# A change to a kernel

A Trainium2 kernel in raw Bass. Each change is traced through the code before it is run; then its result is given, and at the end why.

## The inputs

From the reference program:

~~~python
kernel_name = 'mk_vit_tower_d1_tok_img768_r4_dd4955'
~~~

The reference program's inputs, by name, type and shape:

~~~text
x: float32 [64, 3, 112, 112]
L0_tok_ln_gamma: float32 [3840]
L0_tok_ln_beta: float32 [3840]
L0_tok_W: float32 [3840, 192]
L0_tok_b: float32 [192]
L0_attn_w_attn: float32 [192, 576]
L0_attn_b_attn: float32 [576]
L0_attn_w_proj: float32 [192, 192]
L0_attn_b_proj: float32 [192]
L0_ffn_Ws: float32 [192, 8]
L0_ffn_bs: float32 [8]
L0_ffn_W1: float32 [8, 192, 768]
L0_ffn_b1: float32 [8, 768]
L0_ffn_W2: float32 [8, 768, 192]
L0_ffn_b2: float32 [8, 192]
~~~

## The kernel

This version passes the check below. Parts that the changes do not touch are left out, as marked.

~~~python
from collections import namedtuple
from contextlib import ExitStack
import concourse.bass as bass
from concourse import mybir
from concourse.alu_op_type import AluOpType as ALU
F32 = mybir.dt.float32
BF16 = mybir.dt.bfloat16
I32 = mybir.dt.int32
U32 = mybir.dt.uint32
ACT = mybir.ActivationFunctionType
AX = mybir.AxisListType.X
IMAGES, CH, SIDE, PATCH = 64, 3, 112, 16
GRID = SIDE // PATCH
SEQ = GRID * GRID
TOKENS = IMAGES * SEQ
DIM = 192
HALF = DIM // 2
HEADS, DH = 12, 16
HG = HEADS // 2
EXPERTS, FFN = 8, 768
# ... lines 21 to 23 left out
PAIRS = IMAGES // 2
SLOT = 64
PAIR_TOKENS = 2 * SEQ
# ... lines 27 to 29 left out
BLOCKS = -(-TOKENS // 128)
# ... lines 31 to 33 left out
TILE = 128
TILES = (TOKENS + EXPERTS * (TILE - 1)) // TILE
FT = FFN // 128
FH = FT // 2
EXT = DIM + EXPERTS
EMBED_ROW = EXT + 2 * VROW
# ... lines 40 to 48 stand in the diff
    pixels = []
# ... lines 50 to 55 left out
    place, multiplicity, base = {}, [], 0
# ... lines 57 to 65 left out
KROWS = len(MULTIPLICITY)
# ... lines 67 to 70 left out
def _columns(n):
    global _at
# ... lines 73 to 87 stand in the diff
C_MINUS = _columns(1)
C_WIDTH = _at
def at_least(eng, sem, value):
    if not isinstance(value, int) or value > 0:
        eng.wait_ge(sem, value)
FIRST_BLOCK = Step(0, 0, 0, 0, 0, 0, 0)
def is_first(step):
    return isinstance(step.n, int) and step.n == 0
def last_block(p):
    return min(BLOCKS - 1, (p * PAIR_TOKENS + SPAN - 1) // 128)
ALONE = min(p for p in range(PAIRS) if last_block(p + 3) == BLOCKS - 1)
# ... lines 99 to 103 left out
def moving_tiles(j, u):
    def at(k):
# ... lines 106 to 108 left out
def attention_steps(block_body, pair_body):
    pair = -1
    for block in range(-3, BLOCKS + 2):
        block_body(fixed_steps(block, BLOCKS))
# ... lines 113 to 121 stand in the diff
    for i in range(TILES - 5, TILES + 1):
        body(fixed_steps(i, TILES))
def build(nc, consts, xcol, wtok, gamma_beta, tok_b, wqkv, bqkv, wproj, bproj, wrouter, brouter, w1, b1, w2, b2, out):
    assert PAIRS % 4 == 0 and TILES % 8 == 0 and BLOCKS > W2_PARTS
    with ExitStack() as ctx:
        def sb(name, shape, dt=F32):
            return ctx.enter_context(nc.sbuf_tensor(name, shape, dt))
        def bank(name):
            return ctx.enter_context(nc.psum_tensor(name, [128, 512], F32))
        def sem(name):
# ... lines 132 to 137 stand in the diff
        gb = sb("gb", [KROWS, 2, CHUNKS, SHIFTS])
# ... lines 139 to 178 left out
        smx = sb("smx", [128, HEADS])
# ... lines 180 to 186 left out
        logits = sb("logits", [128, PAIRS, EXPERTS])
        s_ps = ctx.enter_context(nc.psum_tensor("s_ps", [128, 2 * 512], F32))
        s_bank = [s_ps[:, i * 512:(i + 1) * 512] for i in range(2)]
        p0_ps, p1_ps, o_ps, j_ps, y0_ps, y1_ps = (
            bank(n) for n in ("p0_ps", "p1_ps", "o_ps", "j_ps", "y0_ps", "y1_ps"))
        pt_ps, pj_ps = (p0_ps, p1_ps), j_ps[:, 0:EXT]
        y_ps, t1_ps, qk_ps, v_ps = (y0_ps, y1_ps), j_ps[:, 256:512], p0_ps, p1_ps
        c1_ps, c0_ps, fold_ps = s_bank[0], s_bank[1], o_ps
        ws_sum, wp_ws = fold_ps[0:HALF, 400:400 + EXPERTS], fold_ps[:, 416:416 + 2 * EXPERTS].rearrange("p (k e) -> p k e", k=2)
        r_mx = sb("r_mx", [128, PAIRS])
# ... lines 197 to 244 stand in the diff
        def tile_buffer(width):
# ... lines 246 to 250 left out
        yb = tile_buffer(DIM)
        res = [tile_buffer(DIM) for i in range(2)]
        gT = sb("gT", [128, 2, 128])
        g_at = [sb(f"g_at{i}", [128, 1], U32) for i in range(8)]
        s_at = [sb(f"s_at{i}", [128, 1], U32) for i in range(2)]
# ... lines 256 to 268 left out
        sq_done, sqr_done, tok_mm = sem("sq_done"), sem("sqr_done"), sem("tok_mm")
# ... lines 270 to 278 left out
        s_mm, smax, ssub, exp_done, den_done, rden_done, p_done, pt_mm, pt_sb = (
            sem("s_mm"), sem("smax"), sem("ssub"), sem("exp_done"), sem("den_done"), sem("rden_done"),
            sem("p_done"), sem("pt_mm"), sem("pt_sb"))
        pv_mm, oT_done, pj_mm = sem("pv_mm"), sem("oT_done"), sem("pj_mm")
        h1_done, bn2_done, mv2_done, ve2_done, rs2_done, lscaled_done, lg_done = (
            sem("h1_done"), sem("bn2_done"), sem("mv2_done"), sem("ve2_done"), sem("rs2_done"),
# ... lines 285 to 295 stand in the diff
        gt_mm, gT_done, up_mm, gelu_done, down_mm = (
            sem("gt_mm"), sem("gT_done"), sem("up_mm"), sem("gelu_done"), sem("down_mm"))
        yb_done, res_done = sem("yb_done"), sem("res_done")
        g_at_done, s_at_done = sem("g_at_done"), sem("s_at_done")
        res_out = [sem(f"res_out{i}") for i in range(2)]
# ... lines 301 to 312 stand in the diff
            sp.dma_start(gb[:], gamma_beta).then_inc(gb_in, 16)
            for c in range(CHUNKS):
                sp.dma_start(wt_in[:, c, 0], wtok[:, c, 0]).then_inc(wt_in_sem[c], 16)
                sp.dma_start(wt_in[0:LOAD_SHIFTED, c, 1:], wtok[0:LOAD_SHIFTED, c, 1:]).then_inc(wt_in_sem[c], 16)
            def load_x(b):
                at_least(sp, tok_mm, b.n - 3)
                at_least(sp, sq_done, b.n - 3)
                src = xcol[bass.ds(b.n, 1)].rearrange("a k c t -> (a k) c t")
# ... lines 321 to 333 left out
            def load_second_layer(b):
# ... lines 335 to 341 left out
                sp.dma_start(w2_sb[:].rearrange("k e f d -> k (e f d)")[:, part],
                             w2.rearrange("k e f d -> k (e f d)")[:, part]).then_inc(w2_in, 16)
            def block_body(block):
# ... lines 345 to 355 stand in the diff
            def load_embedding(p):
                at_least(sp, h1_done, p.n - 3)
                for a in range(2):
                    sp.dma_start(hin[p.ring][a * SLOT:a * SLOT + SEQ, :],
                                 embed_dram[bass.ds(p.n * PAIR_TOKENS + a * SEQ, SEQ), 0:EXT]).then_inc(hin_in[p.ring], 16)
# ... lines 361 to 375 left out
            def body(pair):
                if p := pair(0):
                    load_values(p)
                if p := pair(-1):
                    load_embedding(p)
# ... lines 381 to 394 stand in the diff
                sp.wait_ge(res_out[i], 16 * (TILES // 2))
        @block.tensor
        def _(pe):
# ... lines 398 to 548 left out
            def project(p):
# ... lines 550 to 555 left out
                for k in range(2):
                    kr = HALF + 1 - k
# ... lines 558 to 592 stand in the diff
                pe.wait_ge(xg_done, t.n + 1)
                at_least(pe, gT_done, t.n)
                pe.transpose(t3_ps[:, 0:128], xg[t.par][:, 0:128], ident)
                pe.transpose(t3_ps[0:DIM - 128, 128:256], xg[t.par][:, 128:DIM], ident).then_inc(gt_mm, 1)
            def up(t):
# ... lines 598 to 605 left out
                for i in range(FH):
                    for hb in range(2):
                        r = slice(hb * 64, hb * 64 + 64)
                        mm = pe.matmul(h_ps[t.par][hb][:, i * TILE:(i + 1) * TILE],
                                       w1s[t.par][r, FFN + i * 128:FFN + (i + 1) * 128], gT[r, 1, :],
                                       start=False, stop=True, skip_group_check=True)
# ... lines 612 to 618 stand in the diff
                        pe.wait_ge(gelu_done, 2 * t.n + 1 + f // FH)
                    mm = pe.matmul(out_ps[t.par][:, 0:DIM], hT[t.par][:, f, :],
                                   w2_sb[:, bass.ds(e, 1), f, :].rearrange("p e d -> p (e d)"),
                                   start=(f == 0), stop=(f == FT - 1))
                mm.then_inc(down_mm, 1)
# ... lines 624 to 637 stand in the diff
            act.wait_ge(gb_in, 16)
            for c in range(CHUNKS):
                if c == 1:
                    act.dma_start(cst[:], consts).then_inc(consts_in, 16)
# ... lines 642 to 691 left out
            def copy_mixed(p):
                act.wait_ge(pv_mm, p.n + 1)
                at_least(act, pj_mm, p.n)
                def tokens_of(x):
                    return x.rearrange("k (h a t) -> k h a t", h=2, a=2)[:, :, :, 0:SEQ]
# ... lines 697 to 702 stand in the diff
                if b := block(-1):
# ... lines 704 to 708 left out
            def body(pair):
# ... lines 710 to 713 left out
                if p := pair(0):
# ... lines 715 to 726 stand in the diff
                    for i in range(FH):
                        f = hb * FH + i
                        ins = act.activation(hT[t.par][:, f, :], h_ps[t.par][hb][:, i * TILE:(i + 1) * TILE], ACT.Gelu,
                                             bias=b1_sb[:, bass.ds(e * FT + f, 1)])
                    ins.then_inc(gelu_done, 1)
# ... lines 732 to 740 stand in the diff
                pads = pool.memset(x[:], 0.0)
# ... lines 742 to 768 left out
            def block_body(block):
                if b := block(0):
                    token_deviation(b)
                    pool.wait_ge(mv1_done, b.n + 1)
                    pool.tensor_tensor(minus1[:], mv1[:, 0:1], cst[:, C_MINUS], ALU.mult).then_inc(minus_done, 1)
                    inverse_deviation(mv1[:, 1:2], ve1[:], rs1[b.par][:], b.n, mv1_done, ve1_done, rs1_done)
                    pool.wait_ge(rs1_done, b.n + 1)
                    pool.wait_ge(minus_done, b.n + 1)
# ... lines 777 to 782 stand in the diff
                                   ALU.mult).then_inc(lscaled_done, 1)
                pool.wait_ge(lscaled_done, p.n + 1)
                pool.tensor_tensor(logits[:, bass.ds(p.n, 1), :].rearrange("p a e -> p (a e)"), lscaled[:], brouter_sb[:], ALU.add)\
                    .then_inc(lg_done, 1)
            def body(pair):
                if p := pair(1):
                    mask_k(p)
                if p := pair(-4):
                    inverse_deviation(row[p.ring][:, VAR:VAR + 1], ve2[:], row[p.ring][:, RSTD:RSTD + 1], p.n,
                                      mv2_done, ve2_done, rs2_done)
# ... lines 793 to 808 stand in the diff
                                        bass.IndirectOffsetOnAxis(ap=g_at[t.slot][:, 0:1], axis=0))\
                    .then_inc(g_in[t.slot], 16)
            def scatter(t):
# ... lines 812 to 818 stand in the diff
                                        res[t.par], None, bounds_check=TOKENS - 1, oob_is_err=False)\
                    .then_inc(res_out[t.par], 16)
            def tile_body(tile):
                if t := tile(5):
                    gather(t)
                if t := tile(-1):
# ... lines 825 to 831 stand in the diff
            dve.memset(one1[:], 1.0)
# ... lines 833 to 835 left out
# ... lines 836 to 842 stand in the diff
            dve.wait_ge(gb_in, 16)
            step = 0
# ... lines 845 to 864 left out
            dve.tensor_scalar(c1[:], c1_ps[:, 0:DIM], cst[:, C_MEAN], None, ALU.mult).then_inc(c1_sb, 1)
            dve.wait_ge(c1_sb, 1)
# ... lines 867 to 877 stand in the diff
                                  mx.unsqueeze(3).to_broadcast([128, 2, HG, SEQ]), ALU.subtract).then_inc(ssub, 1)
            def sum_exps(p):
                dve.wait_ge(exp_done, p.n + 1)
                dve.tensor_reduce(den[:], pr[p.n % 3][:, :, 0:SEQ], AX, ALU.add).then_inc(den_done, 1)
# ... lines 882 to 933 left out
            def block_body(block):
# ... lines 935 to 938 left out
                if b := block(0):
# ... lines 940 to 942 left out
                    if isinstance(b.n, int) and b.n == 4:
# ... lines 944 to 1046 stand in the diff
                x = g[t.slot]
                dve.tensor_scalar(xg[t.par], x[:, 0:DIM], x[:, MEAN:MEAN + 1], x[:, RSTD:RSTD + 1], ALU.subtract, ALU.mult)\
# ... lines 1049 to 1055 left out
                last.then_inc(gT_done, 1)
# ... lines 1057 to 1099 stand in the diff
    c[:, C_MINUS] = -1.0
# ... lines 1101 to 1119 left out
        at = 0
# ... lines 1121 to 1161 left out
~~~

## The check

Each version is built for the chip and then run in the instruction-level simulator with its race detector on. The run must end, and the outputs must be finite and agree with the reference within bounds. A version can fail by a data race, a semaphore race, a deadlock, NaN or inf, wrong values, a read of memory that it has not written, or a refusal by the build. The simulator fills memory that was never written with NaN and refuses most reads of bytes that still belong to an earlier tile.

## Change 1, to the kernel above

~~~diff
--- before.py
+++ after.py
@@ -40,9 +40,13 @@
 MEAN, VAR, RSTD, ROW = EXT, EXT + 1, EXT + 2, EXT + 4
 QKV = 3 * DIM + EXPERTS
 W2_PARTS = 24
-VALUES = 5
-INDEX, PROB = slice(0, 2), slice(2, 5)
-EARLY = PAIRS - 4
+MORE = TILES - EXPERTS
+REGION = -(-TOKENS // TILE) * TILE
+SORTED = EXPERTS * REGION
+ID, PROB = 0, 1
+ENDS = (4, 8, 12, 16, 20, 24, 26, 28, 29, 30, 31, 32)
+GROUPS = tuple(zip((0,) + ENDS, ENDS))
+LATE = 28
 SKIP = 8192
 Step = namedtuple("Step", "n half par quad ring oct slot")
 def window():
@@ -73,15 +77,19 @@
     _at += n
     return slice(_at - n, _at)
 C_IDENT = _columns(128)
-C_IOTA = _columns(128)
 C_BEFORE = _columns(128)
+C_ORDER = _columns(MORE)
+C_AHEAD = _columns(MORE)
+C_BASE = _columns(EXPERTS)
+C_START = _columns(EXPERTS)
+C_NEXT = _columns(EXPERTS)
+C_EXPERT = _columns(EXPERTS)
+C_LAST = _columns(1)
 C_PARITY = _columns(2)
 C_FIRST = _columns(EXPERTS)
-C_PAIR = _columns(PAIRS)
+C_ROWID = _columns(PAIRS)
 C_MEAN = _columns(1)
 C_VALID = _columns(1)
-C_JUNK = _columns(1)
-C_TOKEN = _columns(1)
 C_PICK = _columns(1)
 C_POWER = _columns(1)
 C_EPS = _columns(1)
@@ -113,9 +121,23 @@
         while pair < PAIRS + 4 and (block == BLOCKS + 1 or last_block(pair + 1) + 2 <= block):
             pair_body(fixed_steps(pair, PAIRS))
             pair += 1
-def tiles_loop(eng, body):
+def group_at(step, lag):
+    return next((n for n, (_, end) in enumerate(GROUPS) if end <= LATE and end - 1 + lag == step), None)
+def late_group_at(step, lag):
+    return next((n for n, (_, end) in enumerate(GROUPS) if end > LATE and end - 1 + lag == step), None)
+def group_of(p):
+    return next(n for n, (_, end) in enumerate(GROUPS) if p < end)
+def scatter_order():
+    order, at = {}, 0
+    for step in range(PAIRS + 4):
+        placed = [end for _, end in GROUPS if end - 1 + (7 if end <= LATE else 6) < step]
+        order[step] = range(at, min(at + (1 if step < PAIRS - 7 else 2), max(placed, default=0)))
+        at = max(at, order[step].stop)
+    return order, at
+def tiles_loop(eng, body, table_ready):
     for i in range(-2, 3):
         body(fixed_steps(i, TILES))
+    eng.wait_ge(table_ready, 1)
     with eng.Fori(0, (TILES - 8) // 8) as j:
         for u in range(8):
             body(moving_tiles(j, u))
@@ -132,6 +154,7 @@
             return ctx.enter_context(nc.semaphore(name))
         embed_dram = nc.dram_tensor("token_embed", [TOKENS, EMBED_ROW], F32, kind="Internal").ap()
         rows_dram = nc.dram_tensor("token_rows", [TOKENS, ROW], F32, kind="Internal").ap()
+        sorted_dram = nc.dram_tensor("sorted_tokens", [SORTED + TILE, 2], F32, kind="Internal").ap()
         out_rows = out.rearrange("b s d -> (b s) d")
         cst = sb("cst", [128, C_WIDTH])
         ident = cst[:, C_IDENT]
@@ -197,48 +220,39 @@
         r_sh = sb("r_sh", [128, PAIRS, EXPERTS])
         r_ex = sb("r_ex", [128, PAIRS, EXPERTS])
         r_den = sb("r_den", [128, PAIRS])
-        r_prob = sb("r_prob", [128, PAIRS])
         r_eq = sb("r_eq", [128, PAIRS, EXPERTS])
         r_w = sb("r_w", [128, PAIRS, EXPERTS])
         r_wm = sb("r_wm", [128, PAIRS])
         r_ohb = sb("r_ohb", [128, PAIRS, EXPERTS], BF16)
+        r_total = sb("r_total", [128, len(GROUPS), EXPERTS])
+        r_sums = sb("r_sums", [128, len(GROUPS) + 1, EXPERTS], BF16)
         before_b = sb("before_b", [128, 128], BF16)
         valid_b = sb("valid_b", [128, 128], BF16)
-        iota_b = sb("iota_b", [128, 128], BF16)
-        one1 = sb("one1", [128, EXPERTS * PAIRS])
-        r_cum = sb("r_cum", [128, EXPERTS, PAIRS])
-        r_prev = sb("r_prev", [128, EXPERTS])
+        one1 = sb("one1", [128, EXPERTS])
+        r_off = sb("r_off", [128, PAIRS, EXPERTS])
+        r_pos4 = sb("r_pos4", [128, PAIRS, EXPERTS])
+        r_posf = sb("r_posf", [128, PAIRS])
+        sorted_at = sb("sorted_at", [128, PAIRS], U32)
+        named = sb("named", [128, PAIRS, 2])
+        pick = sb("pick", [128, TILES, 2])
+        blank = sb("blank", [128, SORTED // TILE + 1, 2])
+        base = sb("base", [128, MORE], I32)
         r_cnt = sb("r_cnt", [128, EXPERTS], I32)
         r_nti = sb("r_nti", [128, EXPERTS], I32)
         r_nt = sb("r_nt", [128, EXPERTS])
-        r_end = sb("r_end", [128, EXPERTS])
-        r_start = sb("r_start", [128, EXPERTS])
-        r_base = sb("r_base", [128, EXPERTS])
-        r_off = sb("r_off", [128, PAIRS, EXPERTS])
-        r_off2 = sb("r_off2", [128, PAIRS, EXPERTS])
-        r_pos4 = sb("r_pos4", [128, PAIRS, EXPERTS])
-        r_posf = sb("r_posf", [128, PAIRS])
-        r_pos = sb("r_pos", [128, PAIRS], I32)
-        r_modi = sb("r_modi", [128, PAIRS], I32)
-        r_divi = sb("r_divi", [128, PAIRS], I32)
-        r_mod = sb("r_mod", [128, PAIRS], BF16)
-        r_div = sb("r_div", [128, PAIRS], BF16)
-        r_ends = sb("r_ends", [128, TILES, EXPERTS])
-        r_eidf = sb("r_eidf", [128, TILES])
+        r_end = sb("r_end", [128, EXPERTS + 1])
+        r_from = sb("r_from", [128, 2, EXPERTS + 1])
+        r_step_up = sb("r_step_up", [128, 2, EXPERTS])
+        r_after = sb("r_after", [128, MORE, EXPERTS])
+        r_eidf = sb("r_eidf", [128, MORE])
         eid = sb("eid", [128, TILES], I32)
-        vals = sb("vals", [128, PAIRS, VALUES], BF16)
-        r_res = sb("r_res", [128, PAIRS])
-        r_res2 = sb("r_res2", [128, PAIRS])
-        slot_oh = sb("slot_oh", [128, PAIRS, 128], BF16)
-        tile_oh = sb("tile_oh", [128, PAIRS, TILES], BF16)
-        tile_v = sb("tile_v", [128, PAIRS, VALUES, TILES], BF16)
-        got = sb("got", [128, VALUES, TILES])
-        g_idx = sb("g_idx", [128, TILES])
-        g_empty = sb("g_empty", [128, TILES])
-        g_p12 = sb("g_p12", [128, TILES])
-        prob = sb("prob", [128, TILES])
-        gather_at = sb("gather_at", [128, TILES], U32)
-        scatter_at = sb("scatter_at", [128, TILES], U32)
+        r_pick = sb("r_pick", [128, 2, MORE, EXPERTS])
+        r_picked = sb("r_picked", [128, 2, MORE])
+        r_row = sb("r_row", [128, MORE])
+        r_in = sb("r_in", [128, MORE])
+        r_more = sb("r_more", [128, MORE])
+        gelu_table = sb("gelu_table", [128, 1])
+        rank_ps, count_ps = s_bank[0][:, HG * SEQ:HG * SEQ + 4 * EXPERTS], o_ps[:, 256:256 + EXPERTS]
         w1s = [x_mem[:, 2 * i:2 * i + 2].rearrange("k a f -> k (a f)")[:, 0:FFN + FFN // 2] for i in range(2)]
         b1_sb = sb("b1_sb", [128, EXPERTS * FT])
         tile_mem, tile_at = qk_all[:].rearrange("p a t -> p (a t)"), [0]
@@ -285,11 +299,11 @@
             sem("lscaled_done"), sem("lg_done"))
         row_out = [sem(f"row_out{i}") for i in range(4)]
         r_step = sem("r_step")
-        r_exp, r_counts, r_sb = sem("r_exp"), sem("r_counts"), sem("r_sb")
-        places_done, slots_ready = sem("places_done"), sem("slots_ready")
-        index_ready, index_placed = sem("index_ready"), sem("index_placed")
-        prob_ready, prob_placed, prob_read = sem("prob_ready"), sem("prob_placed"), sem("prob_read")
-        eid_done, idx_done = sem("eid_done"), sem("idx_done")
+        r_shifted, r_exp, r_oh, r_summed, r_rank, rows_placed = (
+            sem("r_shifted"), sem("r_exp"), sem("r_oh"), sem("r_summed"), sem("r_rank"), sem("rows_placed"))
+        counted, blank_set, blank_in, sorted_out = sem("counted"), sem("blank_set"), sem("blank_in"), sem("sorted_out")
+        more_ready, more_in, named_set = sem("more_ready"), sem("more_in"), sem("named_set")
+        pick_in = [sem(f"pick_in{i}") for i in range(EXPERTS)]
         w1_in = [sem(f"w1_in{i}") for i in range(2)]
         g_in = [sem(f"g_in{i}") for i in range(8)]
         xg_done = sem("xg_done")
@@ -301,12 +315,10 @@
         waited = [sem("waited_dve"), sem("waited_pool")]
         def apart(eng):
             eng.sem_inc(waited[0 if eng is nc.vector else 1], 1)
-        def tile_values(eng, values, ready):
-            for n in range(0, PAIRS, 8):
-                for v in range(values.start, values.stop):
-                    ins = eng.tensor_tensor(tile_v[:, n:n + 8, v, :], tile_oh[:, n:n + 8, :],
-                                            vals[:, n:n + 8, v].unsqueeze(2).to_broadcast([128, 8, TILES]), ALU.mult)
-                ins.then_inc(ready, 1)
+        def expert_of(eng, t):
+            if isinstance(t.n, int) and t.n < EXPERTS:
+                return t.n
+            return eng.value_load(eid[0:1, bass.ds(t.n, 1)], min_val=0, max_val=EXPERTS - 1)
         block = ctx.enter_context(nc.Block())
         @block.sync
         def _(sp):
@@ -345,11 +357,17 @@
                 if b := block(3):
                     load_x(b)
                 if (b := block(0)) and is_first(b):
+                    sp.wait_ge(blank_set, 2)
+                    sp.dma_start(sorted_dram.rearrange("(p a) v -> p a v", p=128), blank[:]).then_inc(blank_in, 16)
+                if (b := block(0)) and is_first(b):
                     load_first_layer()
                 if b := block(-2):
                     store_embedding(b)
                 if (b := block(0)) and not is_first(b):
                     load_second_layer(b)
+            def load_picks(first, count, at, done):
+                sp.dma_start(pick[:, first:first + count, :],
+                             sorted_dram[bass.ds(at, count * TILE)].rearrange("(a p) v -> p a v", a=count)).then_inc(done, 16)
             def embeddings_stored(p):
                 for b in range(p.n * PAIR_TOKENS // 128, ((p.n + 1) * PAIR_TOKENS - 1) // 128 + 1):
                     sp.wait_ge(emb_out[b % 4], 16 * (b // 4 + 1))
@@ -381,14 +399,23 @@
                 if p := pair(-4):
                     store_rows(p)
             attention_steps(block_body, body)
-            sp.wait_ge(eid_done, 1)
+            sp.wait_ge(tok_mm, BLOCKS)
+            sp.wait_ge(sq_done, BLOCKS)
             def tile_body(tile):
                 if t := tile(2):
+                    if isinstance(t.n, int) and t.n == 2:
+                        sp.wait_ge(sorted_out, 16 * PAIRS)
+                        for e in range(EXPERTS):
+                            load_picks(e, 1, e * REGION, pick_in[e])
+                        sp.wait_ge(more_ready, 1)
+                        for i in range(MORE):
+                            at = sp.value_load(base[0:1, i:i + 1], min_val=0, max_val=SORTED)
+                            load_picks(EXPERTS + i, 1, at, more_in)
                     at_least(sp, up_mm, 2 * (t.n - 1))
-                    e = sp.value_load(eid[0:1, bass.ds(t.n, 1)], min_val=0, max_val=EXPERTS - 1)
+                    e = expert_of(sp, t)
                     sp.dma_start(w1s[t.par], w1[bass.ds(e, 1)].rearrange("e k f -> (e k) f"))\
                         .then_inc(w1_in[t.par], 16)
-            tiles_loop(sp, tile_body)
+            tiles_loop(sp, tile_body, more_ready)
             for i in range(4):
                 sp.wait_ge(row_out[i], 32 * (PAIRS // 4))
             for i in range(2):
@@ -558,35 +585,49 @@
                     mm = pe.matmul(pj_ps, oT[0:kr, k, :], wproj_sb[0:kr, k, :],
                                    start=(k == 0), stop=(k == 1))
                 mm.then_inc(pj_mm, 1)
+            def rank(n, at):
+                first, end = GROUPS[n]
+                size = end - first
+                pe.wait_ge(ssub, min(at, PAIRS))
+                pe.wait_ge(r_oh, n + 1)
+                at_least(pe, r_summed, n)
+                at_least(pe, rows_placed, n)
+                dst = rank_ps.rearrange("p (a e) -> p a e", e=EXPERTS)
+                mm = pe.matmul(dst[:, 0:size], before_b[:, :], r_ohb[:, first:end], start=True, stop=False)
+                for lag in range(1, size):
+                    pe.matmul(dst[:, lag:size], valid_b[:, :], r_ohb[:, first:end - lag], start=False, stop=False)
+                mm = pe.matmul(dst[:, 0:size], valid_b[:, :], r_sums[:, n:n + 1].to_broadcast([128, size, EXPERTS]),
+                               start=False, stop=True)
+                mm.then_inc(r_rank, 1)
+            step = [-2]
             def body(pair):
+                step[0] += 1
                 if p := pair(-4):
                     project(p)
                 if p := pair(0):
                     first_scores(p)
+                if (n := group_at(step[0], 7)) is not None:
+                    rank(n, step[0])
+                if (n := late_group_at(step[0], 6)) is not None:
+                    rank(n, step[0])
                 if p := pair(-3):
                     mix(p)
                 if p := pair(0):
                     last_scores(p)
                 if p := pair(-2):
-                    if p.n >= ALONE:
+                    if ALONE <= p.n < PAIRS - 2:
                         keep_busy(p)
                     turn_probs(p)
             attention_steps(block_body, body)
-            pe.wait_ge(r_counts, 2)
-            flat = r_ohb[:].rearrange("p a e -> p (a e)")
-            pe.matmul(s_bank[0][:, 0:PAIRS * EXPERTS], before_b[:, :], flat, start=True, stop=True)
-            pe.matmul(s_bank[1][:, 0:PAIRS * EXPERTS], valid_b[:, :], r_ohb[:].rearrange("p a e -> p e a"), start=True, stop=True)\
-                .then_inc(r_sb, 1)
-            def place(values, dst, ready, done):
-                for n in range(PAIRS):
-                    if n % 8 == 0:
-                        pe.wait_ge(slots_ready, n // 8 + 1)
-                        pe.wait_ge(ready, n // 8 + 1)
-                    mm = pe.matmul(dst[:, 0:TILES * (values.stop - values.start)], slot_oh[:, n, :],
-                                   tile_v[:, n, values, :].rearrange("p v t -> p (v t)"),
-                                   start=(n == 0), stop=(n == PAIRS - 1))
-                mm.then_inc(done, 1)
-            place(INDEX, o_ps, index_ready, index_placed)
+            for n, (_, end) in enumerate(GROUPS):
+                if end - 1 + 6 > PAIRS + 3:
+                    rank(n, PAIRS)
+            pe.wait_ge(r_summed, len(GROUPS))
+            pe.wait_ge(oT_done, PAIRS)
+            pe.wait_ge(pt_sb, 2 * PAIRS)
+            pe.matmul(count_ps, valid_b[:, :], r_sums[:, len(GROUPS)], start=True, stop=True).then_inc(counted, 1)
+            for i in range(40):
+                pe.matmul(pt_ps[i % 2][:, 384:512], ident, ident, start=True, stop=True)
             h_ps, out_ps, t3_ps = ((s_bank[0], s_bank[1]), (y0_ps, y1_ps)), (p0_ps, p1_ps), j_ps
             pe.wait_ge(w2_in, 16 * (W2_PARTS + 1))
             def turn_rows(t):
@@ -612,7 +653,7 @@
                         if i == FH - 1:
                             mm.then_inc(up_mm, 1)
             def down(t):
-                e = pe.value_load(eid[0:1, bass.ds(t.n, 1)], min_val=0, max_val=EXPERTS - 1)
+                e = expert_of(pe, t)
                 at_least(pe, yb_done, t.n - 1)
                 for f in range(FT):
                     if f % FH == 0:
@@ -624,14 +665,11 @@
             def tile_body(tile):
                 if t := tile(0):
                     up(t)
-                    if isinstance(t.n, int) and t.n == 0:
-                        place(PROB, o_ps, prob_ready, prob_placed)
                 if t := tile(1):
                     turn_rows(t)
                 if t := tile(-1):
                     down(t)
-            pe.wait_ge(eid_done, 1)
-            tiles_loop(pe, tile_body)
+            tiles_loop(pe, tile_body, more_ready)
         @block.scalar
         def _(act):
             act.dma_start(tokb[:], tok_b.rearrange("(a d) -> a d", a=1)).then_inc(consts_in, 16)
@@ -697,6 +735,11 @@
                 act.copy(tokens_of(oT[0:HALF, :, :].rearrange("k h t -> k (h t)")), tokens_of(o_ps[0:HALF, 0:256]))\
                     .then_inc(oT_done, 1)
             act.wait_ge(init_done, 1)
+            def route_exps(n):
+                first, end = GROUPS[n]
+                act.wait_ge(r_shifted, n + 1)
+                act.activation(r_ex[:, first:end], r_sh[:, first:end], ACT.Exp).then_inc(r_exp, 1)
+            step = [-2]
             def block_body(block):
                 if b := block(-2):
                     copy_block(b)
@@ -715,12 +758,19 @@
                     exps(p)
                 if p := pair(-2):
                     copy_probs(p)
+                step[0] += 1
+                if (n := group_at(step[0], 6)) is not None:
+                    route_exps(n)
+                if (n := late_group_at(step[0], 6)) is not None:
+                    route_exps(n)
             attention_steps(block_body, body)
-            act.wait_ge(r_exp, 2)
-            act.activation(r_ex[:], r_sh[:], ACT.Exp).then_inc(r_exp, 1)
+            for n, (_, end) in enumerate(GROUPS):
+                if end - 1 + 6 > PAIRS + 3:
+                    route_exps(n)
+            act.activation(gelu_table[:], cst[:, C_EPS], ACT.Gelu)
             def gelus(t):
                 h_ps = ((s_bank[0], s_bank[1]), (y0_ps, y1_ps))
-                e = act.value_load(eid[0:1, bass.ds(t.n, 1)], min_val=0, max_val=EXPERTS - 1)
+                e = expert_of(act, t)
                 at_least(act, down_mm, t.n - 1)
                 for hb in range(2):
                     act.wait_ge(up_mm, 2 * t.n + 1 + hb)
@@ -732,9 +782,8 @@
             def tile_body(tile):
                 if t := tile(0):
                     gelus(t)
-            act.wait_ge(eid_done, 1)
             act.wait_ge(b1_in, 16)
-            tiles_loop(act, tile_body)
+            tiles_loop(act, tile_body, more_ready)
         @block.gpsimd
         def _(pool):
             for x in (*hin, *vb, *emb):
@@ -777,6 +826,15 @@
                     pool.tensor_tensor(nm1[b.par][:], minus1[:], rs1[b.par][:], ALU.mult).then_inc(nm1_done, 1)
                     at_least(pool, v_sb, b.n - 3)
                     pool.tensor_tensor(sd1[b.ring][:], ve1[:], rs1[b.par][:], ALU.mult).then_inc(sd1_done, 1)
+            def sort_rows(p):
+                pool.wait_ge(rows_placed, group_of(p) + 1)
+                pool.wait_ge(blank_in, 16)
+                pool.wait_ge(named_set, 1)
+                pool.indirect_dma_start(sorted_dram[:, :], bass.IndirectOffsetOnAxis(ap=sorted_at[:, p:p + 1], axis=0),
+                                        named[:, p, :], None, bounds_check=SORTED - 1, oob_is_err=False)\
+                    .then_inc(sorted_out, 16)
+            order, sorted_in_steps = scatter_order()
+            step = [-2]
             def scale_logits(p):
                 pool.wait_ge(rs2_done, p.n + 1)
                 pool.tensor_tensor(lscaled[:], row[p.ring][:, DIM:EXT], row[p.ring][:, RSTD:RSTD + 1].to_broadcast([128, EXPERTS]),
@@ -793,16 +851,22 @@
                     scale_logits(p)
                 if p := pair(0):
                     divide(p)
+                step[0] += 1
+                for p in order.get(step[0], ()):
+                    sort_rows(p)
             attention_steps(block_body, body)
-            pool.wait_ge(places_done, 1)
-            tile_values(pool, INDEX, index_ready)
-            pool.wait_ge(idx_done, 1)
+            for p in range(sorted_in_steps, PAIRS):
+                sort_rows(p)
             for i in range(4):
                 pool.wait_ge(row_out[i], 32 * (PAIRS // 4))
             def gather(t):
                 at_least(pool, res_done, t.n - 7)
+                if isinstance(t.n, int) and t.n < EXPERTS:
+                    pool.wait_ge(pick_in[t.n], 16)
+                else:
+                    pool.wait_ge(more_in, 16 * MORE)
                 apart(pool)
-                pool.tensor_copy(g_at[t.slot][:], gather_at[:, bass.ds(t.n, 1)]).then_inc(g_at_done, 1)
+                pool.tensor_tensor(g_at[t.slot][:], pick[:, bass.ds(t.n, 1), ID], cst[:, C_LAST], ALU.min).then_inc(g_at_done, 1)
                 pool.wait_ge(g_at_done, t.n + 1)
                 apart(pool)
                 pool.indirect_dma_start(g[t.slot], None, rows_dram[:, :],
@@ -812,7 +876,7 @@
                 pool.wait_ge(res_done, t.n + 1)
                 at_least(pool, res_out[t.par], t.half * 16)
                 apart(pool)
-                pool.tensor_copy(s_at[t.par][:], scatter_at[:, bass.ds(t.n, 1)]).then_inc(s_at_done, 1)
+                pool.tensor_copy(s_at[t.par][:], pick[:, bass.ds(t.n, 1), ID]).then_inc(s_at_done, 1)
                 pool.wait_ge(s_at_done, t.n + 1)
                 apart(pool)
                 pool.indirect_dma_start(out_rows, bass.IndirectOffsetOnAxis(ap=s_at[t.par][:, 0:1], axis=0),
@@ -825,7 +889,7 @@
                     scatter(t)
             for n in range(3):
                 gather(fixed_steps(n, TILES)(0))
-            tiles_loop(pool, tile_body)
+            tiles_loop(pool, tile_body, more_ready)
         @block.vector
         def _(dve):
             dve.memset(ones[:], 1.0)
@@ -836,7 +900,11 @@
             dve.memset(wqkv_sb[HALF:HALF + 1, 0, 3 * DIM:QKV], 0.0)
             for x in row:
                 dve.memset(x[:, RSTD + 1:ROW], 0.0)
-            dve.memset(r_prev[:, 0:1], 0.0)
+            dve.memset(blank[:, :, ID], float(SKIP)).then_inc(blank_set, 1)
+            dve.memset(blank[:, :, PROB], 0.0).then_inc(blank_set, 1)
+            dve.memset(r_sums[:, 0], 0.0)
+            dve.memset(r_end[:, 0:1], 0.0)
+            dve.memset(r_from[:, :, 0], 0.0)
             for x in pr:
                 last = dve.memset(x[:, :, SEQ:SLOT], 0.0)
             last.then_inc(init_done, 1)
@@ -867,11 +935,12 @@
             for c in range(CHUNKS):
                 dve.tensor_tensor(weff[:, c, 0:DIM], weff[:, c, 0:DIM], c1[0:KROWS, :], ALU.subtract)\
                     .then_inc(centred, 1)
+            src = s_ps[:].rearrange("p (r c) -> p r c", r=2)[:, :, 0:HG * SEQ].rearrange("p r (h t) -> p r h t", t=SEQ)
+            mx = smx[:].rearrange("p (r h) -> p r h", r=2)
+            def top_scores(p):
+                dve.wait_ge(s_mm, p.n + 1)
+                dve.tensor_reduce(mx, src, AX, ALU.max).then_inc(smax, 1)
             def shift_scores(p):
-                dve.wait_ge(s_mm, p.n + 1)
-                src = s_ps[:].rearrange("p (r c) -> p r c", r=2)[:, :, 0:HG * SEQ].rearrange("p r (h t) -> p r h t", t=SEQ)
-                mx = smx[:].rearrange("p (r h) -> p r h", r=2)
-                dve.tensor_reduce(mx, src, AX, ALU.max).then_inc(smax, 1)
                 at_least(dve, pt_mm, 2 * p.n - 4)
                 dve.wait_ge(smax, p.n + 1)
                 dve.tensor_tensor(pr[p.n % 3][:, :, 0:SEQ].rearrange("p (r h) t -> p r h t", r=2), src,
@@ -944,103 +1013,158 @@
                         extend_projection()
             dve.tensor_copy(valid_b[:], cst[:, C_VALID].to_broadcast([128, 128]))
             dve.tensor_copy(before_b[:], cst[:, C_BEFORE])
-            dve.tensor_copy(iota_b[:], cst[:, C_IOTA])
+            dve.tensor_copy(eid[:, 0:EXPERTS], cst[:, C_EXPERT])
+            dve.tensor_copy(named[:, :, ID], cst[:, C_ROWID]).then_inc(named_set, 1)
             done = [0]
+            tops, weighed, sums = {}, {}, {}
             def issue(ins):
                 done[0] += 1
                 ins.then_inc(r_step, 1)
+                return done[0]
             def need(step):
                 dve.wait_ge(r_step, step)
-            def step_(ins):
-                issue(ins)
-                need(done[0])
-            def first_choices(n0, n1):
-                pairs = slice(n0, n1)
-                def over(x):
-                    return x.unsqueeze(2).to_broadcast([128, n1 - n0, EXPERTS])
-                dve.wait_ge(lg_done, n1)
-                step_(dve.tensor_reduce(r_mx[:, pairs], logits[:, pairs], AX, ALU.max))
-                dve.tensor_tensor(r_sh[:, pairs], logits[:, pairs], over(r_mx[:, pairs]), ALU.subtract).then_inc(r_exp, 1)
-                step_(dve.tensor_tensor(r_eq[:, pairs], logits[:, pairs], over(r_mx[:, pairs]), ALU.is_equal))
-                step_(dve.tensor_tensor(r_w[:, pairs], r_eq[:, pairs],
-                                        cst[:, C_FIRST].unsqueeze(1).to_broadcast([128, n1 - n0, EXPERTS]), ALU.mult))
-                step_(dve.tensor_reduce(r_wm[:, pairs], r_w[:, pairs], AX, ALU.max))
-                dve.tensor_tensor(r_ohb[:, pairs], r_w[:, pairs], over(r_wm[:, pairs]), ALU.is_equal).then_inc(r_counts, 1)
+            def over(x, n):
+                return x.unsqueeze(2).to_broadcast([128, n, EXPERTS])
+            def top_logit(n):
+                first, end = GROUPS[n]
+                dve.wait_ge(lg_done, end)
+                tops[n] = issue(dve.tensor_reduce(r_mx[:, first:end], logits[:, first:end], AX, ALU.max))
+            def shift_logits(n):
+                first, end = GROUPS[n]
+                top = over(r_mx[:, first:end], end - first)
+                need(tops[n])
+                dve.tensor_tensor(r_sh[:, first:end], logits[:, first:end], top, ALU.subtract).then_inc(r_shifted, 1)
+                weighed[n] = issue(dve.tensor_tensor(r_eq[:, first:end], logits[:, first:end], top, ALU.is_equal))
+            def weigh_choices(n):
+                first, end = GROUPS[n]
+                need(weighed[n])
+                weighed[n] = issue(dve.tensor_tensor(
+                    r_w[:, first:end], r_eq[:, first:end],
+                    cst[:, C_FIRST].unsqueeze(1).to_broadcast([128, end - first, EXPERTS]), ALU.mult))
+            def top_choice(n):
+                first, end = GROUPS[n]
+                need(weighed[n])
+                weighed[n] = issue(dve.tensor_reduce(r_wm[:, first:end], r_w[:, first:end], AX, ALU.max))
+            def choose(n):
+                first, end = GROUPS[n]
+                need(weighed[n])
+                dve.tensor_tensor(r_ohb[:, first:end], r_w[:, first:end], over(r_wm[:, first:end], end - first), ALU.is_equal)\
+                    .then_inc(r_oh, 1)
+            def count_choices(n):
+                first, end = GROUPS[n]
+                dve.wait_ge(r_oh, n + 1)
+                sums[n] = issue(dve.tensor_reduce(r_total[:, n], r_ohb[:, first:end].rearrange("p a e -> p e a"), AX, ALU.add))
+            def add_choices(n):
+                need(sums[n])
+                at_least(dve, r_summed, n)
+                dve.tensor_tensor(r_sums[:, n + 1], r_sums[:, n], r_total[:, n], ALU.add).then_inc(r_summed, 1)
+            def offset(n):
+                first, end = GROUPS[n]
+                dve.wait_ge(r_rank, n + 1)
+                sums[n] = issue(dve.tensor_tensor(
+                    r_off[:, first:end], rank_ps.rearrange("p (a e) -> p a e", e=EXPERTS)[:, 0:end - first],
+                    cst[:, C_BASE].unsqueeze(1).to_broadcast([128, end - first, EXPERTS]), ALU.add))
+            def own_offset(n):
+                first, end = GROUPS[n]
+                need(sums[n])
+                sums[n] = issue(dve.tensor_tensor(r_pos4[:, first:end], r_off[:, first:end], r_ohb[:, first:end], ALU.mult))
+                dve.wait_ge(r_exp, n + 1)
+                weighed[n] = issue(dve.tensor_reduce(r_den[:, first:end], r_ex[:, first:end], AX, ALU.add))
+            def position(n):
+                first, end = GROUPS[n]
+                need(sums[n])
+                sums[n] = issue(dve.tensor_reduce(r_posf[:, first:end], r_pos4[:, first:end], AX, ALU.add))
+                need(weighed[n])
+                dve.reciprocal(named[:, first:end, PROB], r_den[:, first:end])
+            def place_rows(n):
+                first, end = GROUPS[n]
+                need(sums[n])
+                dve.tensor_copy(sorted_at[:, first:end], r_posf[:, first:end]).then_inc(rows_placed, 1)
+            step = [-2]
             def body(pair):
+                step[0] += 1
+                now, then = group_at(step[0], 5), group_at(step[0], 6)
+                placing = group_at(step[0], 7)
                 if p := pair(-4):
                     residual(p)
+                if now is not None:
+                    top_logit(now)
+                if then is not None:
+                    choose(then)
+                if p := pair(0):
+                    top_scores(p)
+                if placing is not None:
+                    offset(placing)
                 if p := pair(0):
                     shift_scores(p)
+                if now is not None:
+                    shift_logits(now)
+                if then is not None:
+                    count_choices(then)
+                if placing is not None:
+                    own_offset(placing)
                 if p := pair(-4):
                     row_statistics(p)
-                    if p.n == PAIRS - 1:
-                        first_choices(0, EARLY)
+                if now is not None:
+                    weigh_choices(now)
+                if then is not None:
+                    add_choices(then)
+                if placing is not None:
+                    position(placing)
                 if p := pair(0):
                     sum_exps(p)
+                if now is not None:
+                    top_choice(now)
+                if placing is not None:
+                    place_rows(placing)
+                if (n := late_group_at(step[0], 6)) is not None:
+                    place_late(n)
+                if (n := late_group_at(step[0], 5)) is not None:
+                    choose_late(n)
+            def choose_late(n):
+                top_logit(n)
+                shift_logits(n)
+                weigh_choices(n)
+                top_choice(n)
+                choose(n)
+                count_choices(n)
+                add_choices(n)
+            def place_late(n):
+                offset(n)
+                own_offset(n)
+                position(n)
+                place_rows(n)
             attention_steps(block_body, body)
-            first_choices(EARLY, PAIRS)
-            dve.tensor_copy(vals[:, :, 0], cst[:, C_TOKEN].to_broadcast([128, PAIRS]))
-            dve.tensor_copy(vals[:, :, 1], cst[:, C_PAIR])
-            dve.wait_ge(r_sb, 1)
-            before = s_bank[0][:, 0:PAIRS * EXPERTS].rearrange("p (a e) -> p a e", e=EXPERTS)
-            step_(dve.tensor_tensor_scan(r_cum[:].rearrange("p e a -> p (e a)"), one1[:],
-                                         s_bank[1][:, 0:EXPERTS * PAIRS], 0.0, ALU.mult, ALU.add))
-            ends = r_cum[:, :, PAIRS - 1]
-            issue(dve.tensor_copy(r_prev[:, 1:EXPERTS], r_cum[:, 0:EXPERTS - 1, PAIRS - 1]))
-            issue(dve.tensor_tensor(r_off[:], before, r_cum[:].rearrange("p e a -> p a e"), ALU.add))
-            need(done[0] - 1)
-            step_(dve.scalar_tensor_tensor(out=r_cnt[:], in0=ends, scalar=float(TILE - 1), in1=r_prev[:],
-                                           op0=ALU.add, op1=ALU.subtract))
+            for n, (_, end) in enumerate(GROUPS):
+                if end - 1 + 6 > PAIRS + 3:
+                    if end - 1 + 5 > PAIRS + 3:
+                        choose_late(n)
+                    place_late(n)
+            def step_(ins):
+                need(issue(ins))
+            dve.wait_ge(counted, 1)
+            step_(dve.tensor_scalar(r_cnt[:], count_ps, 1.0, -1.0, ALU.max, ALU.add))
             step_(dve.tensor_scalar(r_nti[:], r_cnt[:], 7, None, ALU.logical_shift_right))
             step_(dve.tensor_copy(r_nt[:], r_nti[:]))
-            step_(dve.tensor_tensor_scan(r_end[:], one1[:, 0:EXPERTS], r_nt[:], 0.0, ALU.mult, ALU.add))
-            issue(dve.tensor_tensor(r_start[:], r_end[:], r_nt[:], ALU.subtract))
-            issue(dve.tensor_tensor(r_ends[:], r_end[:].unsqueeze(1).to_broadcast([128, TILES, EXPERTS]),
-                                    cst[:, C_IOTA][:, 0:TILES].unsqueeze(2).to_broadcast([128, TILES, EXPERTS]),
-                                    ALU.is_le))
-            need(done[0] - 1)
-            issue(dve.scalar_tensor_tensor(out=r_base[:], in0=r_start[:], scalar=float(TILE), in1=r_prev[:],
-                                           op0=ALU.mult, op1=ALU.subtract))
-            need(done[0] - 1)
-            issue(dve.tensor_reduce(r_eidf[:], r_ends[:], AX, ALU.add))
-            need(done[0] - 1)
-            issue(dve.tensor_tensor(r_off2[:], r_off[:], r_base[:].unsqueeze(1).to_broadcast([128, PAIRS, EXPERTS]),
-                                    ALU.add))
-            need(done[0] - 1)
-            dve.tensor_scalar(eid[:], r_eidf[:], float(EXPERTS - 1), None, ALU.min).then_inc(eid_done, 1)
-            need(done[0])
-            step_(dve.tensor_tensor(r_pos4[:], r_off2[:], r_ohb[:], ALU.mult))
-            step_(dve.tensor_reduce(r_posf[:], r_pos4[:], AX, ALU.add))
-            step_(dve.tensor_copy(r_pos[:], r_posf[:]))
-            dve.tensor_scalar(r_modi[:], r_pos[:], TILE - 1, None, ALU.bitwise_and)
-            step_(dve.tensor_scalar(r_divi[:], r_pos[:], 7, None, ALU.logical_shift_right))
-            dve.tensor_copy(r_mod[:], r_modi[:])
-            step_(dve.scalar_tensor_tensor(out=r_div[:], in0=r_divi[:], scalar=1.0,
-                                           in1=cst[:, C_JUNK].to_broadcast([128, PAIRS]),
+            step_(dve.tensor_tensor_scan(r_end[:, 1:], one1[:], r_nt[:], 0.0, ALU.mult, ALU.add))
+            issue(dve.scalar_tensor_tensor(out=r_from[:, 0, 1:], in0=r_end[:, 0:EXPERTS], scalar=-float(TILE), in1=cst[:, C_NEXT],
                                            op0=ALU.mult, op1=ALU.add))
-            dve.tensor_tensor(tile_oh[:], r_div[:].unsqueeze(2).to_broadcast([128, PAIRS, TILES]),
-                              iota_b[:, 0:TILES].unsqueeze(1).to_broadcast([128, PAIRS, TILES]), ALU.is_equal)\
-                .then_inc(places_done, 1)
-            for n in range(0, PAIRS, 8):
-                dve.tensor_tensor(slot_oh[:, n:n + 8, :], r_mod[:, n:n + 8].unsqueeze(2).to_broadcast([128, 8, 128]),
-                                  iota_b[:].unsqueeze(1).to_broadcast([128, 8, 128]), ALU.is_equal).then_inc(slots_ready, 1)
-            dve.wait_ge(index_placed, 1)
-            step_(dve.tensor_copy(got[:, INDEX], o_ps[:, 0:2 * TILES].rearrange("p (v t) -> p v t", v=2)))
-            dve.tensor_scalar(g_empty[:], got[:, 0], 0.0, float(SKIP), ALU.is_equal, ALU.mult)
-            step_(dve.scalar_tensor_tensor(out=g_idx[:], in0=got[:, 1], scalar=float(PAIR_TOKENS), in1=got[:, 0],
-                                           op0=ALU.mult, op1=ALU.add))
-            dve.tensor_scalar(gather_at[:], g_idx[:], -1.0, 0.0, ALU.add, ALU.max)
-            dve.scalar_tensor_tensor(out=scatter_at[:], in0=g_idx[:], scalar=-1.0, in1=g_empty[:],
-                                     op0=ALU.add, op1=ALU.add).then_inc(idx_done, 1)
-            dve.wait_ge(r_exp, 3)
-            step_(dve.tensor_reduce(r_den[:], r_ex[:], AX, ALU.add))
-            step_(dve.reciprocal(r_prob[:], r_den[:]))
-            step_(dve.tensor_copy(vals[:, :, 2], r_prob[:]))
-            step_(dve.tensor_tensor(r_res[:], r_prob[:], vals[:, :, 2], ALU.subtract))
-            step_(dve.tensor_copy(vals[:, :, 3], r_res[:]))
-            step_(dve.tensor_tensor(r_res2[:], r_res[:], vals[:, :, 3], ALU.subtract))
-            step_(dve.tensor_copy(vals[:, :, 4], r_res2[:]))
-            tile_values(dve, PROB, prob_ready)
+            step_(dve.tensor_tensor(r_from[:, 1, 1:], count_ps, cst[:, C_START], ALU.add))
+            issue(dve.tensor_tensor(r_step_up[:], r_from[:, :, 1:], r_from[:, :, 0:EXPERTS], ALU.subtract))
+            step_(dve.tensor_tensor(r_after[:], r_end[:, 0:EXPERTS].unsqueeze(1).to_broadcast([128, MORE, EXPERTS]),
+                                    cst[:, C_ORDER].unsqueeze(2).to_broadcast([128, MORE, EXPERTS]), ALU.is_le))
+            for i in range(2):
+                ins = dve.tensor_tensor(r_pick[:, i], r_after[:],
+                                        r_step_up[:, i:i + 1].to_broadcast([128, MORE, EXPERTS]), ALU.mult)
+            issue(ins)
+            step_(dve.tensor_reduce(r_eidf[:], r_after[:], AX, ALU.add))
+            issue(dve.tensor_scalar(eid[:, EXPERTS:], r_eidf[:], -1.0, None, ALU.add))
+            step_(dve.tensor_reduce(r_picked[:], r_pick[:], AX, ALU.add))
+            step_(dve.tensor_tensor(r_row[:], r_picked[:, 0], cst[:, C_AHEAD], ALU.add))
+            step_(dve.tensor_tensor(r_in[:], r_row[:], r_picked[:, 1], ALU.is_lt))
+            step_(dve.scalar_tensor_tensor(out=r_more[:], in0=r_row[:], scalar=-float(SORTED), in1=r_in[:],
+                                           op0=ALU.add, op1=ALU.mult))
+            dve.tensor_scalar(base[:], r_more[:], float(SORTED), None, ALU.add).then_inc(more_ready, 1)
             def norm_rows(t):
                 dve.wait_ge(g_in[t.slot], 16 * (t.oct + 1))
                 at_least(dve, gt_mm, t.n - 1)
@@ -1057,43 +1181,43 @@
             for n in range(2):
                 norm_rows(fixed_steps(n, TILES)(0))
             copy_rows(FIRST_BLOCK)
-            dve.wait_ge(prob_placed, 1)
-            dve.tensor_copy(got[:, PROB], o_ps[:, 0:3 * TILES].rearrange("p (v t) -> p v t", v=3)).then_inc(prob_read, 1)
-            dve.wait_ge(prob_read, 1)
-            step_(dve.tensor_tensor(g_p12[:], got[:, 2], got[:, 3], ALU.add))
-            step_(dve.tensor_tensor(prob[:], g_p12[:], got[:, 4], ALU.add))
             out_ps = (p0_ps, p1_ps)
             dve.wait_ge(w2_in, 16 * (W2_PARTS + 1))
             def tile_body(tile):
                 if (t := tile(1)) and not is_first(t):
                     copy_rows(t)
                 if t := tile(-1):
-                    e = dve.value_load(eid[0:1, bass.ds(t.n, 1)], min_val=0, max_val=EXPERTS - 1)
+                    e = expert_of(dve, t)
                     dve.wait_ge(down_mm, t.n + 1)
                     at_least(dve, res_done, t.n)
                     dve.tensor_tensor(yb, out_ps[t.par][:, 0:DIM],
                                       b2_sb[:, bass.ds(e, 1), :].rearrange("p e d -> p (e d)"), ALU.add).then_inc(yb_done, 1)
                     dve.wait_ge(yb_done, t.n + 1)
                     at_least(dve, res_out[t.par], t.half * 16)
-                    dve.scalar_tensor_tensor(out=res[t.par], in0=yb, scalar=prob[:, bass.ds(t.n, 1)],
+                    dve.scalar_tensor_tensor(out=res[t.par], in0=yb, scalar=pick[:, bass.ds(t.n, 1), PROB],
                                              in1=g[t.slot][:, 0:DIM], op0=ALU.mult, op1=ALU.add).then_inc(res_done, 1)
                 if (t := tile(2)) and not (isinstance(t.n, int) and t.n < 2):
                     norm_rows(t)
-            tiles_loop(dve, tile_body)
+            tiles_loop(dve, tile_body, more_ready)
 def constants():
     import numpy as np
     c = np.zeros((128, C_WIDTH), np.float32)
     p = np.arange(128)
     c[:, C_IDENT] = np.eye(128)
-    c[:, C_IOTA] = p[None, :]
-    c[:, C_BEFORE] = np.where((p[:, None] >= p[None, :]) & (p % SLOT < SEQ)[:, None], -1, 0)
+    valid, expert = p % SLOT < SEQ, np.arange(EXPERTS)[None, :]
+    c[:, C_BEFORE] = (p[:, None] < p[None, :]) & valid[:, None]
+    c[:, C_ORDER] = np.arange(MORE)[None, :]
+    c[:, C_AHEAD] = np.arange(MORE)[None, :] * TILE
+    c[:, C_BASE] = expert * REGION + np.where(valid, 0, 2 * SORTED)[:, None]
+    c[:, C_START] = expert * REGION
+    c[:, C_NEXT] = expert * REGION + TILE
+    c[:, C_EXPERT] = expert
+    c[:, C_LAST] = TOKENS - 1
     c[:, C_PARITY] = p[:, None] // DH % 2 == np.arange(2)[None, :]
     c[:, C_FIRST] = EXPERTS - np.arange(EXPERTS)[None, :]
-    c[:, C_PAIR] = np.arange(PAIRS)[None, :]
+    c[:, C_ROWID] = np.arange(PAIRS)[None, :] * PAIR_TOKENS + (p // SLOT * SEQ + p % SLOT)[:, None]
     c[:KROWS, C_MEAN] = np.asarray(MULTIPLICITY, np.float64)[:, None] / PATCH_DIM
-    c[:, C_VALID] = (p % SLOT < SEQ)[:, None]
-    c[:, C_JUNK] = (p % SLOT >= SEQ)[:, None] * 64.0
-    c[:, C_TOKEN] = (p // SLOT * SEQ + p % SLOT + 1)[:, None]
+    c[:, C_VALID] = valid[:, None]
     c[:, C_PICK] = (p % 64 == 0)[:, None]
     c[:, C_POWER] = -0.5
     c[:, C_EPS] = LN_EPS
~~~

### Trace

1. Hunks in order.
- Constants: TOKENS=3136, PAIRS=32, TILES=4152//128=32, MORE=24, REGION=3200, SORTED=25600; twelve GROUPS.
- `c` columns: order, ahead, base, start, next, expert, last, row id; iota, junk, token and pair go.
- Schedule helpers; `tiles_loop` waits `table_ready` between its fixed and moving trips.
- `sorted_dram` [25728, 2]; SBUF swaps; `rank_ps` = bank s0 columns 294:326, `count_ps` = o_ps 256:264.
- Semaphores: 12 out, 21 in; `tile_values` becomes `expert_of`.
- SP: blank fill, pick loads, new waits before `w1s`.
- PE: `rank`, count, 40 filler matmuls, shorter `keep_busy`; `place` goes.
- ACT: grouped Exp, one Gelu into `gelu_table`.
- Pool: `sort_rows` scatters, indices from `pick`.
- DVE: routing spread over steps, tile table, `prob` replaced by `pick`.

2. Space. `slot_oh` (8192 B), `tile_oh` (2048 B) and `tile_v` (10240 B) leave. The largest arrivals are `blank` 201*2*4=1608 B and `r_pick` 1536 B. Usage falls. The semaphore count rises by 9.

3. Blank fill. Does `"(p a) v -> p a v"` match? 25728=128*201, and `blank` has 25600//128+1=201 columns. SP waits `blank_set` 2, both increments from DVE memsets near that engine's start. Every scatter waits `blank_in` 16, so the fill lands first.

4. Step counters. Each `step=[-2]` becomes -1 on the first body call, which is pair -1; the last call is 35. Early group 0 (end 4): DVE chooses at 8 and 9, PE ranks and DVE places at 10. Group 7 (end 28): 32, 33, 34. Late groups 8 and 9 (29, 30): choose at 33, 34 and place at 34, 35. Group 10 (31): choose at 35, place after the loop (36>35). Group 11 (32): both after (36, 37>35). PE and ACT use the same `end-1+6 > PAIRS+3` tail. Each group occurs exactly once per engine.

5. Can these waits cycle? Step 34 is densest. PE: `project(30)`, rank(7), rank(8), mix(31). rank(8) needs `r_oh` 9 (choose_late at DVE step 33), `r_summed` 8 (step 33), `rows_placed` 8. The last comes from DVE step 34: `residual(30)`, whose projection is already issued, then offset, own_offset with `r_exp` 8, which ACT issues at the end of its step 33. No need of mix(31). DVE `place_late(8)` then needs `r_exp` 9, at ACT step 34, whose input is `r_shifted` 9 from DVE step 33; ACT may first need mix(31), which is free by then. Step 35: rank(9) needs `r_oh` 10 and `rows_placed` 9, both from the DVE end of step 34. `choose_late(11)` needs `lg_done` 32, from Pool work on pair 31 at step 35. No cycle on the printed edges.

6. Pool order. `scatter_order` admits pairs only from groups placed at a strictly smaller step. A scatter at Pool step s waits on DVE step s-1 or earlier. After the loop the remaining pairs follow. Coverage is 0..31, so `sorted_out` reaches 512, and SP waits for exactly `16 * PAIRS`, the full total.

7. Bank s0 shared by rank and scores. Does DVE read it while PE writes? `pe.wait_ge(ssub, min(at, PAIRS))` at step s covers reads of score pairs through s-1. `top_scores(s)` waits `s_mm` s+1, incremented after rank in PE order. `offset` sits between `top_scores` and `shift_scores`, so `ssub` s+1 follows the rank read. Consecutive late ranks wait `rows_placed` n, which follows `offset(n-1)`. The bodies of `first_scores` and `keep_busy` are left out; an unseen write there cannot be judged.

8. Accumulation bits. The PSUM page says the first matmul clears bits of the whole bank. Rank's matmuls are contiguous on PE, and the first covers all of `dst[:, 0:size]`; later ones add. Data of finished scores stays. Whether a score group spans `first_scores` and `last_scores` is in left-out lines; no printed line shows one.

9. Rank arithmetic. `before_b[k,m]` = k<m and valid k, giving earlier tokens in the same pair. For size 4, lags 1..3 add earlier pairs of the group; `r_sums[:, n]` adds earlier groups, entry 0 being memset. Per-partition counts are at most 32, exact in BF16. Invalid partitions get base 51200, above `SORTED - 1`, so they are skipped. Valid positions stay below 25600, exact in FP32.

10. Same-engine reads. `choose` needs `weighed[n]`, `add_choices` needs `sums[n]`, `position` needs both, `place_rows` needs the new `sums[n]`. `reciprocal` into `named` precedes the `sorted_at` copy that carries `rows_placed`; the PSUM page makes VectorE a strict FIFO, so the later completion covers it.

11. `count_ps`. PE waits `oT_done` 32, so ACT has left o_ps; nothing printed writes o_ps afterwards. The 40 fillers touch p0/p1 after `pt_sb` 64. No bank meeting there.

12. Tile table by example: counts 300, 0, 129, … give extras 2, 0, 1. `r_end` = 0, 2, 2, 3. For i=0 only expert 0 has start<=0, so eid 0, row 128<300. For i=2 experts 0, 1, 2 count, so eid 2; the differences telescope to -2*128+6400+128, plus 256 gives 6528<6529. Past the end `r_in`=0 gives base 25600, the blank tile. Total tiles cannot exceed 32: an empty expert costs one tile, and seven empty give 7+25=32. Values stay far below 2^24.

13. Table chain order. `r_from[0]` uses `issue`, and the next `step_` waits a larger count. The first `r_pick` product is followed by the second with the count, and the reduction comes after the `need` of `r_eidf`. `eid[:, 8:]` is written before `base`, which carries `more_ready`.

14. Readers of `eid`. Fixed tiles below 8 return an integer. Moving trips begin after `eng.wait_ge(table_ready, 1)` and may read entries 2..7, written by `dve.tensor_copy(eid[:, 0:EXPERTS], cst[:, C_EXPERT])`. No unwritten read.

15. Picks. SP loads 0..7 on separate semaphores and 24 more on `more_in`, waited at 384. Fixed gathers reach tile 7; later ones take the `more_in` branch. DVE's PROB read follows `g_in`, behind Pool's pick wait. Blank ID 8192: gather clamps to 3135, scatter exceeds 3135 and is dropped; PROB 0 is finite.

16. Is `w1s` over x_mem safe earlier than before? `load_x` frees a slot through `tok_mm` and `sq_done`; SP now waits both at BLOCKS. The g, xg and hT buffers over `qk_all` start after all `row_out`, behind attention.

17. Legality. `tensor_tensor` min on GpSimd takes two SBUF [128,1] operands; no Pool access to PSUM. VectorE additions have one PSUM input each. SP holds 24 new value loads of `base`; the register budget is not shown.

18. Forecast: no certain fault appears. The riskiest access is the rank tile in the score bank, closed by the `ssub` wait and by `offset` standing before `shift_scores`. Left over are hidden score code and SP registers. A pass is expected.

Verdict before the run: it passes the check (chance of passing: 80 in 100).

### Result

The version was refused by the build.

~~~text
AssertionError: tensor_tensor on nc.gpsimd: an integer min needs in0, in1 and out of one dtype, got dt.float32, dt.float32 and dt.uint32 (neuron-cc: NCC_EBIR028 "Integer TensorTensor operation min requires matching dtypes for all operands"); convert first, or use nc.vector.tensor_tensor
  line 1283, in kernel: build(nc, *args, out)
  line 787, in build: @block.gpsimd
  line 891, in _: gather(fixed_steps(n, TILES)(0))
  line 869, in gather: pool.tensor_tensor(g_at[t.slot][:], pick[:, bass.ds(t.n, 1), ID], cst[:, C_LAST], ALU.min).then_inc(g_at_done, 1)
~~~

## Why change 1 failed

Another version passed the same check. Against the failing version:

~~~diff
--- before.py
+++ after.py
@@ -43,7 +43,7 @@
 MORE = TILES - EXPERTS
 REGION = -(-TOKENS // TILE) * TILE
 SORTED = EXPERTS * REGION
-ID, PROB = 0, 1
+ID, PROB, AT = 0, 1, 2
 ENDS = (4, 8, 12, 16, 20, 24, 26, 28, 29, 30, 31, 32)
 GROUPS = tuple(zip((0,) + ENDS, ENDS))
 LATE = 28
@@ -84,7 +84,6 @@
 C_START = _columns(EXPERTS)
 C_NEXT = _columns(EXPERTS)
 C_EXPERT = _columns(EXPERTS)
-C_LAST = _columns(1)
 C_PARITY = _columns(2)
 C_FIRST = _columns(EXPERTS)
 C_ROWID = _columns(PAIRS)
@@ -154,7 +153,7 @@
             return ctx.enter_context(nc.semaphore(name))
         embed_dram = nc.dram_tensor("token_embed", [TOKENS, EMBED_ROW], F32, kind="Internal").ap()
         rows_dram = nc.dram_tensor("token_rows", [TOKENS, ROW], F32, kind="Internal").ap()
-        sorted_dram = nc.dram_tensor("sorted_tokens", [SORTED + TILE, 2], F32, kind="Internal").ap()
+        sorted_dram = nc.dram_tensor("sorted_tokens", [SORTED + TILE, 3], F32, kind="Internal").ap()
         out_rows = out.rearrange("b s d -> (b s) d")
         cst = sb("cst", [128, C_WIDTH])
         ident = cst[:, C_IDENT]
@@ -233,9 +232,9 @@
         r_pos4 = sb("r_pos4", [128, PAIRS, EXPERTS])
         r_posf = sb("r_posf", [128, PAIRS])
         sorted_at = sb("sorted_at", [128, PAIRS], U32)
-        named = sb("named", [128, PAIRS, 2])
-        pick = sb("pick", [128, TILES, 2])
-        blank = sb("blank", [128, SORTED // TILE + 1, 2])
+        named = sb("named", [128, PAIRS, 3])
+        pick = sb("pick", [128, TILES, 3])
+        blank = sb("blank", [128, SORTED // TILE + 1, 3])
         base = sb("base", [128, MORE], I32)
         r_cnt = sb("r_cnt", [128, EXPERTS], I32)
         r_nti = sb("r_nti", [128, EXPERTS], I32)
@@ -866,7 +865,7 @@
                 else:
                     pool.wait_ge(more_in, 16 * MORE)
                 apart(pool)
-                pool.tensor_tensor(g_at[t.slot][:], pick[:, bass.ds(t.n, 1), ID], cst[:, C_LAST], ALU.min).then_inc(g_at_done, 1)
+                pool.tensor_copy(g_at[t.slot][:], pick[:, bass.ds(t.n, 1), AT]).then_inc(g_at_done, 1)
                 pool.wait_ge(g_at_done, t.n + 1)
                 apart(pool)
                 pool.indirect_dma_start(g[t.slot], None, rows_dram[:, :],
@@ -901,7 +900,7 @@
             for x in row:
                 dve.memset(x[:, RSTD + 1:ROW], 0.0)
             dve.memset(blank[:, :, ID], float(SKIP)).then_inc(blank_set, 1)
-            dve.memset(blank[:, :, PROB], 0.0).then_inc(blank_set, 1)
+            dve.memset(blank[:, :, PROB:], 0.0).then_inc(blank_set, 1)
             dve.memset(r_sums[:, 0], 0.0)
             dve.memset(r_end[:, 0:1], 0.0)
             dve.memset(r_from[:, :, 0], 0.0)
@@ -1014,7 +1013,8 @@
             dve.tensor_copy(valid_b[:], cst[:, C_VALID].to_broadcast([128, 128]))
             dve.tensor_copy(before_b[:], cst[:, C_BEFORE])
             dve.tensor_copy(eid[:, 0:EXPERTS], cst[:, C_EXPERT])
-            dve.tensor_copy(named[:, :, ID], cst[:, C_ROWID]).then_inc(named_set, 1)
+            dve.tensor_copy(named[:, :, ID], cst[:, C_ROWID])
+            dve.tensor_copy(named[:, :, AT], cst[:, C_ROWID]).then_inc(named_set, 1)
             done = [0]
             tops, weighed, sums = {}, {}, {}
             def issue(ins):
@@ -1212,7 +1212,6 @@
     c[:, C_START] = expert * REGION
     c[:, C_NEXT] = expert * REGION + TILE
     c[:, C_EXPERT] = expert
-    c[:, C_LAST] = TOKENS - 1
     c[:, C_PARITY] = p[:, None] // DH % 2 == np.arange(2)[None, :]
     c[:, C_FIRST] = EXPERTS - np.arange(EXPERTS)[None, :]
     c[:, C_ROWID] = np.arange(PAIRS)[None, :] * PAIR_TOKENS + (p // SLOT * SEQ + p % SLOT)[:, None]
~~~

The message fixes the rule: a GpSimd `tensor_tensor` that counts as an integer min needs `in0`, `in1` and `out` of one dtype. Change 1 breaks it in `gather`: `pool.tensor_tensor(g_at[t.slot][:], pick[:, bass.ds(t.n, 1), ID], cst[:, C_LAST], ALU.min)`. `pick` and `cst` are made by `sb` with its default `F32`; `g_at` is `U32`. The triple is float32, float32, uint32, exactly as reported, at the first `gather` call (n = 0). The uint32 output is likely what makes the builder treat the min as integer. The kernel before used a one-input `pool.tensor_copy` from the already clamped U32 `gather_at`, so no min stood in `gather`.

The min had one job: bringing the blank ID 8192 down to 3135. Real row ids are at most 3135 already. The repair cures the need. It adds a column `AT` to `named`, `pick`, `blank` and `sorted_dram`, fills it with `C_ROWID` for tokens, and widens the zero memset to `PROB:`, so blank slots gather row 0. `gather` is again a `tensor_copy`, from F32 to U32. `ID` keeps 8192 in blank slots, so their scatters are still dropped.

On a chip. The build refuses this version, so no program exists and nothing reaches a chip.

The trace in hindsight. Step 17 went wrong. "`tensor_tensor` min on GpSimd takes two SBUF [128,1] operands; no Pool access to PSUM" checked the memory and the shape and left out the dtypes, as if the write into `g_at` converted as a `tensor_copy` does. The printed declarations `g_at ... U32` and `pick = sb("pick", [128, TILES, 2])` show the mix of dtypes, and the change swaps a one-input copy for a two-input ALU operation. That was ground for doubt: the skill's GPSIMD page ties its exact integer add to one 32-bit dtype for both inputs and the output. The rule for min comes from the message.

Step 15 built on the same line: "gather clamps to 3135" describes an instruction that the build refuses. Step 18 then named the rank tile as the riskiest access. The recounted numbers hold: 12 semaphores out and 21 in, 4152//128 = 32 tiles, 7+25 = 32.

To carry over. When a change replaces a GpSimd copy by a two-input `tensor_tensor` such as min, write down the dtypes of both inputs and the output. By the builder's message, an integer min there needs all three to be the same.
